# A change to a kernel

A Trainium2 kernel in raw Bass for eight cores. Each change is traced through the code before it is run; then its result is given, and at the end why.

## The kernel

This version passes the check below. Lines that stand in the diff are not repeated here, as marked.

~~~python
from contextlib import ExitStack
import concourse.bass as bass
from concourse import mybir
F32 = mybir.dt.float32
BF16 = mybir.dt.bfloat16
F32R = mybir.dt.float32r
ALU = mybir.AluOpType
ACT = mybir.ActivationFunctionType
AX = mybir.AxisListType
# ... lines 10 to 18 stand in the diff
    TILES = T // P
    DH = wkv_all.shape[3]
    REP = wq.shape[2] // DH
    HKV = 8
# ... lines 23 to 44 stand in the diff
        return sum(b <= n for b in blocks)
    def gu_count(n, m):
        return 2 * n + m + 1 if n < BY_MATRIX else BY_MATRIX + n + 1
    with ExitStack() as ctx:
        def sb(name, shape, dt=F32):
            return ctx.enter_context(nc.sbuf_tensor(name, shape, dt))
        def ps(name, shape):
            return ctx.enter_context(nc.psum_tensor(name, shape, F32))
        def sem(name):
            return ctx.enter_context(nc.semaphore(name))
        acc = sb("acc", [P, TILES, E])
        xn = sb("xn", [P, TILES, E])
        xT_hi = sb("xT_hi", [P, KB, T], F32R)
        xT_lo = sb("xT_lo", [P, KB, T], F32R)
        w_raw = sb("w_raw", [P, NBLK, MATS, E])
        gu_hi = sb("gu_hi", [P, GU_RING, 2, E], F32R)
        gu_lo = sb("gu_lo", [P, GU_RING, 2, E], F32R)
        dn_hi = sb("dn_hi", [P, DN_RING, E], F32R)
        dn_lo = sb("dn_lo", [P, DN_RING, E], F32R)
        gate = sb("gate", [P, H_RING, T])
        h_hi = sb("h_hi", [P, H_RING, T], F32R)
        h_lo = sb("h_lo", [P, H_RING, T], F32R)
# ... lines 67 to 81 stand in the diff
        total = sb("total", [P, TILES, D])
# ... lines 83 to 95 stand in the diff
        ps_y = ps("ps_y", [P, TILES, BANK])
        ps_kv = ps("ps_kv", [P, TILES, 2 * DH])
        ps_scale = ps("ps_scale", [P, BANK])
        scale_ps = ps_scale[:, 0:NBLK * SCALES].rearrange("p (n s) -> p n s", n=NBLK)
# ... lines 100 to 109 stand in the diff
            sem(s) for s in ("dn_scaled_dve", "dn_scaled_act", "dn_hi_done", "dn_lo_done"))
        wkv_hi_done, wkv_lo_done, wq_summed, wq_hi_done, wq_lo_done = (
            sem(s) for s in ("wkv_hi_done", "wkv_lo_done", "wq_summed", "wq_hi_done", "wq_lo_done"))
# ... lines 113 to 126 stand in the diff
                sp.dma_start(w_raw[:, n, GATE:UP + 1], w_all[n, :, GATE:UP + 1]).then_inc(gu_in[n], 16)
            def load_down(n):
# ... lines 129 to 145 stand in the diff
            sp.wait_ge(stored, 16 * len(OUT_PIECES))
        @block.tensor
        def _(pe):
            def warm(count):
# ... lines 150 to 201 stand in the diff
                        pe.wait_ge(freed, n - 1)
                    pe.wait_ge(gu_hi_done, gu_count(n, m))
                    parts = [(kb, w, xt) for w, xt in ((gu_hi, xT_hi), (gu_hi, xT_lo), (gu_lo, xT_hi))
                             for kb in range(KB)]
                    for i, (kb, w, xt) in enumerate(parts):
                        if i == 2 * KB:
                            pe.wait_ge(gu_lo_done, gu_count(n, m))
                        last = pe.matmul(ps_m[:, n % 2, 0:T], w[:, n % GU_RING, m, kb * P:(kb + 1) * P], xt[:, kb, :],
                                         start=(i == 0), stop=(i == len(parts) - 1))
                    last.then_inc(done, 1)
            def down_parts(n):
                hi, lo = h_hi[:, n % H_RING], h_lo[:, n % H_RING]
                w_hi, w_lo = dn_hi[:, n % DN_RING], dn_lo[:, n % DN_RING]
                return [(hi, w_hi), (hi, w_lo), (lo, w_hi)]
            def down_tile(n, t, first=False, final=False):
                for i, (h, w) in enumerate(down_parts(n)):
                    last = pe.matmul(ps_y[:, t, :], h[:, t * P:(t + 1) * P], w, start=first and i == 0,
                                     stop=final and i == 2)
                return last
            def wait_down(n):
                pe.wait_ge(dn_lo_done, n + 1)
# ... lines 223 to 229 stand in the diff
                last.then_inc(y_done, 1)
            def last_downs():
                wait_down(LAST - 1)
                down_tile(LAST - 1, 0)
                wait_down(LAST)
                down_tile(LAST, 0, final=True).then_inc(tile_done, 1)
                down_tile(LAST - 1, 1)
# ... lines 237 to 272 stand in the diff
            def matrix_hi(n, m):
                act.wait_ge(gu_scaled, gu_count(n, m))
                nc.scalar.copy(gu_hi[:, n, m], w_raw[:, n, m]).then_inc(gu_hi_done, 1)
            def gate_up_hi(n):
                act.wait_ge(gu_scaled, gu_count(n, UP))
                if n >= GU_RING:
                    act.wait_ge(u_done, n - GU_RING + 1)
                nc.scalar.copy(gu_hi[:, n % GU_RING], w_raw[:, n, GATE:UP + 1]).then_inc(gu_hi_done, 1)
            def down_scale(n):
                act.wait_ge(dn_in[n], 16)
                for j in range(KB):
                    w = w_raw[:, n, DOWN, j * P:(j + 1) * P]
                    s = DOWN * KB + j
                    last = nc.scalar.mul(w, w, scale[:, n, s:s + 1])
                last.then_inc(dn_scaled_act, 1)
            def down_hi(n):
                if n in DN_SCALED_BY_ACT:
                    act.wait_ge(dn_scaled_act, upto(DN_SCALED_BY_ACT, n))
                else:
                    act.wait_ge(dn_scaled_dve, n + 1)
# ... lines 293 to 301 stand in the diff
                    act.wait_ge(prod_done, n - H_RING + 1)
                nc.scalar.activation(gate[:, n % H_RING], ps_g[:, n % 2, 0:T], ACT.Silu).then_inc(silu_done, 1)
            def hidden_hi(n):
                act.wait_ge(prod_done, n + 1)
# ... lines 306 to 346 stand in the diff
                pool.wait_ge(gu_hi_done, gu_count(n, UP))
                nc.gpsimd.tensor_tensor(gu_lo[:, n % GU_RING], w_raw[:, n, GATE:UP + 1],
                                        gu_hi[:, n % GU_RING].bitcast(F32), ALU.subtract).then_inc(gu_lo_done, 1)
            def down_lo(n):
                pool.wait_ge(dn_hi_done, n + 1)
# ... lines 352 to 417 stand in the diff
                nc.vector.tensor_tensor(w, w, scale_operand(scale_ps[:, n], m * KB, KB), ALU.mult
                                        ).then_inc(gu_scaled, 1)
            def scale_gate_up(n):
                dve.wait_ge(gu_in[n], 16)
                w = w_raw[:, n, GATE:UP + 1].rearrange("p m (kb n) -> p (m kb) n", kb=KB)
                nc.vector.tensor_tensor(w, w, scale_operand(scale_ps[:, n], 0, 2 * KB), ALU.mult).then_inc(gu_scaled, 1)
            def scale_down(n):
                dve.wait_ge(dn_in[n], 16)
                w = by_kb(w_raw[:, n, DOWN])
                nc.vector.tensor_tensor(w, w, scale_operand(scale_ps[:, n], DOWN * KB, KB), ALU.mult
                                        ).then_inc(dn_scaled_dve, 1)
            def hidden_product(n):
                dve.wait_ge(silu_done, n + 1)
                dve.wait_ge(u_done, n + 1)
                up = ps_u[:, n % 2, 0:T]
                nc.vector.tensor_tensor(up, gate[:, n % H_RING], up, ALU.mult).then_inc(prod_done, 1)
            def hidden_lo(n):
                dve.wait_ge(hhi_done, n + 1)
                if n >= H_RING:
                    dve.wait_ge(y_done, n - H_RING + 1)
                nc.vector.tensor_tensor(h_lo[:, n % H_RING], ps_u[:, n % 2, 0:T], h_hi[:, n % H_RING].bitcast(F32),
                                        ALU.subtract).then_inc(hlo_done, 1)
            def sum_query_weights():
                dve.wait_ge(wq_in, 16)
                nc.vector.tensor_reduce(wq_sum[:], wq_raw[:].rearrange("p kb (n r) -> p kb n r", r=REP), AX.X,
# ... lines 443 to 449 stand in the diff
                ins.then_inc(att_ops, 1)
            def att_wait():
                dve.wait_ge(att_ops, att[0])
            deh = products.rearrange("p (d e h) -> p d e h", d=D, e=D)
# ... lines 454 to 461 stand in the diff
                k = ps_kv[:, t, 0:DH].rearrange("p (e h) -> p e h", e=D)
                att_op(nc.vector.tensor_tensor(deh, q.unsqueeze(2).broadcast_to([P, D, D, HKV]),
                                               k.unsqueeze(1).broadcast_to([P, D, D, HKV]), ALU.mult))
            def score_sums(t):
                att_wait()
                att_op(nc.vector.tensor_reduce(scores[:, t], deh, AX.X, ALU.add))
            def subtract_top():
                att_wait()
                att_op(nc.vector.tensor_reduce(top[:], scores[:], AX.X, ALU.max))
                att_wait()
                nc.vector.tensor_tensor(scores[:], scores[:], top[:].unsqueeze(3).broadcast_to([P, TILES, D, D]),
                                        ALU.subtract).then_inc(exp_ready, 1)
            def softmax_total():
                dve.wait_ge(exp_done, 1)
                att_op(nc.vector.tensor_reduce(total[:], scores[:], AX.X, ALU.add))
                att_wait()
                att_op(nc.vector.reciprocal(total[:], total[:]))
            def value_products(t):
                att_wait()
                v = ps_kv[:, t, DH:2 * DH].rearrange("p (e h) -> p h e", e=D)
                att_op(nc.vector.tensor_tensor(dhe, scores[:, t].unsqueeze(2).broadcast_to([P, D, HKV, D]),
                                               v.unsqueeze(1).broadcast_to([P, D, HKV, D]), ALU.mult))
            def value_sums(t):
                att_wait()
                att_op(nc.vector.tensor_reduce(att_out[:, t].rearrange("p (d h) -> p d h", d=D), dhe, AX.X, ALU.add))
            def add_attention():
                att_wait()
                o = att_out[:].rearrange("p t (d h) -> p t d h", d=D)
                att_op(nc.vector.tensor_tensor(o, o, total[:].unsqueeze(3).broadcast_to([P, TILES, D, HKV]), ALU.mult))
                att_wait()
                a = acc[:].rearrange("p t (n r) -> p t n r", r=REP)
# ... lines 493 to 530 stand in the diff
            for i, (t, cols) in enumerate(OUT_PIECES):
                dve.wait_ge(tile_done, t + 1)
                nc.vector.tensor_tensor(acc[:, t, cols], acc[:, t, cols], ps_y[:, t, cols], ALU.add
                                        ).then_inc(acc_done, 1)
def kernel(L0_attn_x, L0_attn_Wq, L0_attn_bq, L0_attn_Wk, L0_attn_bk, L0_attn_Wv, L0_attn_bv,
           L0_ffn_w1, L0_ffn_w1_scale, L0_ffn_w3, L0_ffn_w3_scale, L0_ffn_w2, L0_ffn_w2_scale):
    import numpy as np
    import concourse.bacc as bacc
    from concourse.bass_utils import run_bass_kernel_spmd
    def rows_first(w):
        n, k = w.shape
        return w.reshape(n // P, P, k // P, P).transpose(0, 3, 2, 1).reshape(n // P, P, k)
    def k_blocks(w):
        w = np.asarray(w)
        return w.reshape(w.shape[0] // P, P, -1).transpose(1, 0, 2)
    x = np.asarray(L0_attn_x)
    x_parts = x.reshape(CORES, -1, x.shape[-1])
    w1, w3, w2 = (np.asarray(w) for w in (L0_ffn_w1, L0_ffn_w3, L0_ffn_w2))
    inter, dim = w1.shape
    w_all = np.stack([rows_first(w1), rows_first(w3), w2.T.reshape(inter // P, P, dim)], axis=2)
    scales = np.concatenate([np.asarray(L0_ffn_w1_scale), np.asarray(L0_ffn_w3_scale),
# ... lines 552 to 562 stand in the diff
    in_maps = [{"x": np.ascontiguousarray(part), **shared} for part in x_parts]
    nc = bacc.Bacc("TRN2", target_bir_lowering=False, num_devices=1)
    args = [nc.dram_tensor(name, a.shape, mybir.dt.from_np(a.dtype), kind="ExternalInput").ap()
            for name, a in in_maps[0].items()]
    out = nc.dram_tensor("out", x_parts[0].shape, F32, kind="ExternalOutput").ap()
    fused_block(nc, *args, out)
    result = run_bass_kernel_spmd(nc, in_maps, core_ids=list(range(CORES)))
    return np.stack([r["out"] for r in result.results]).reshape(x.shape)
~~~

## The check

Each version is built for the chip and then run in the instruction-level simulator with its race detector on. The run must end, and the outputs must be finite and agree with the reference within bounds. A version can fail by a data race, a semaphore race, a deadlock, NaN or inf, wrong values, a read of memory that it has not written, or a refusal by the build. The simulator fills memory that was never written with NaN and refuses most reads of bytes that still belong to an earlier tile. The race detector takes semaphore waits and drains, with what follows from them, as order. Queue order serves between TensorE's matmuls and transposes, except in the row-tile case below; on another engine it does not order a compute instruction's write after an earlier compute instruction's read, whatever the distance. It also counts as data races, when nothing orders them, two engines on one PSUM bank and 32-partition quadrant, reads included; two matmuls from different row tiles of one tiling mode into one bank and quadrant; and two Pool instructions in which different Q7 cores both read or both write the same 16 partitions, the cores being counted from each operand's start partition. A wait on an engine's compute instruction covers its earlier compute instructions. Most reads of SBUF or PSUM bytes last written under another tensor's name are refused, padding included.

## Change 1, to the kernel above

~~~diff
--- before.py
+++ after.py
@@ -10,9 +10,9 @@
 CORES = 8
 P = 128
 EPS = 1e-5
-WARM_UP = 6
+WARM_UP, WARM_UP_MORE = 9, 4
 GATE, UP, DOWN = 0, 1, 2
-def fused_block(nc: bass.Bass, x, rows, wq, wkv_all, w_all, out):
+def fused_block(nc: bass.Bass, x, scales, biases, wq, wkv_all, w_all, out):
     T, E = x.shape
     NBLK, _, MATS, _ = w_all.shape
     KB = E // P
@@ -23,22 +23,21 @@
     D = DH // HKV
     SCALES = MATS * KB
     BANK = 512
-    GU_RING, DN_RING, H_RING = 4, 4, 3
+    QKV = 3 * DH
+    GU_RING, DN_RING, H_RING = 4, 4, 4
     LAST = NBLK - 1
+    BIAS_LO = 32
     BY_MATRIX = 3
     assert TILES == 2 and T <= BANK and DH == P and DH * REP == E == BANK and TILES * 2 * DH <= BANK
-    assert NBLK * SCALES <= BANK and NBLK > 8 and rows.shape == (REP, 3 * DH + NBLK * SCALES)
-    SCALE_AT = {1: [3, 4], 2: [5, 6]} | {n: [n + 4] for n in range(3, NBLK - 4)}
-    SPLIT_AT = {1: [3], 2: [4, 5]} | {n: [n + 3] for n in range(3, NBLK - 3)}
-    DN_SCALE_AT = {2: [2], 3: [3, 4], 4: [5, 6]} | {n: [n + 2] for n in range(5, NBLK - 2)}
-    DN_SPLIT_AT = {1: [0], 2: [1], 3: [2], 4: [3, 4], 5: [5, 6]} | {n: [n + 1] for n in range(6, NBLK - 1)}
+    assert NBLK * SCALES <= BANK and NBLK > 8 and biases.shape == (BIAS_LO + REP, QKV)
+    SCALE_AT = {1: [3], 2: [4], 3: [5, 6, 7]} | {n: [n + 4] for n in range(4, NBLK - 4)}
+    SPLIT_AT = {2: [3], 3: [4, 5], 4: [6], 5: [7, 8]} | {n: [n + 3] for n in range(6, NBLK - 3)}
+    DN_AT = {2: [0, 1]} | {n: [n - 1] for n in range(3, NBLK - 1)} | {NBLK - 1: [NBLK - 2, NBLK - 1]}
     DN_SCALED_BY_ACT = range(2, NBLK)
     DOWN_AT = {3: [0, 1]} | {n: [n - 2] for n in range(4, NBLK)}
-    EXP_STEP = 7
-    LN_STEPS = [("stats", 0), ("moments", 0), ("half_var", 0), ("stats", 1), ("guess", 0), ("newton", 0), ("rstd", 0),
-                ("moments", 1), ("half_var", 1), ("guess", 1), ("newton", 1), ("rstd", 1)]
+    EXP_STEP = 8
+    LN_STEPS = ["stats0", "moments0", "less_mean0", "stats1", "moments1", "var_eps", "half", "square", "newton", "rstd"]
     OUT_PIECES = [(0, slice(0, E)), (1, slice(0, E // 2)), (1, slice(E // 2, E))]
-    ROW_BQ, ROW_BKV, ROW_SCALES = slice(0, DH), slice(DH, 3 * DH), slice(3 * DH, 3 * DH + NBLK * SCALES)
     x_tiles = x.rearrange("(t p) e -> t p e", p=P)
     out_tiles = out.rearrange("(t p) e -> t p e", p=P)
     def upto(blocks, n):
@@ -67,15 +66,16 @@
         wq_raw = sb("wq_raw", [P, KB, DH * REP])
         wq_sum = sb("wq_sum", [P, KB, DH])
         wkv = sb("wkv", [P, KB, 2, DH])
-        wq_hi = sb("wq_hi", [P, KB, DH], F32R)
-        wq_lo = sb("wq_lo", [P, KB, DH], F32R)
-        wkv_hi = sb("wkv_hi", [P, KB, 2, DH], F32R)
-        wkv_lo = sb("wkv_lo", [P, KB, 2, DH], F32R)
-        row = sb("row", [REP, 3 * DH + NBLK * SCALES])
+        wqkv_hi = sb("wqkv_hi", [P, KB, 3, DH], F32R)
+        wqkv_lo = sb("wqkv_lo", [P, KB, 3, DH], F32R)
+        scale_row = sb("scale_row", [1, NBLK * SCALES])
+        bias_raw = sb("bias_raw", [BIAS_LO + REP, QKV])
+        bias_parts = sb("bias_parts", [BIAS_LO + REP, QKV], F32R)
         scale = sb("scale", [P, NBLK, SCALES])
         warm_up = sb("warm_up", [P, BANK], BF16)
         ident = sb("ident", [P, P])
         ones = sb("ones", [P, P])
+        ones_r = sb("ones_r", [BIAS_LO + REP, P], F32R)
         query = sb("query", [P, TILES, DH])
         scores = sb("scores", [P, TILES, D, D])
         top = sb("top", [P, TILES, D])
@@ -83,13 +83,10 @@
         att_out = sb("att_out", [P, TILES, DH])
         stats = sb("stats", [P, TILES, 6])
         mean_var = sb("mean_var", [P, TILES, 2])
-        half_var = sb("half_var", [P, TILES])
-        std = sb("std", [P, TILES])
-        guess = sb("guess", [P, TILES])
-        rstd = sb("rstd", [P, TILES])
-        newton = sb("newton", [P, TILES])
-        eps = sb("eps", [P, 1])
-        warm = sb("warm", [P, 2])
+        less_mean = sb("less_mean", [P, 1])
+        var_eps, half, guess, square, newton, rstd, power = (
+            sb(s, [P, TILES]) for s in ("var_eps", "half", "guess", "square", "newton", "rstd", "power"))
+        warm = sb("warm", [P, 1])
         products = wq_raw[:].rearrange("p kb n -> p (kb n)")
         ps_g = ps("ps_g", [P, 2, BANK])
         ps_u = ps("ps_u", [P, 2, BANK])
@@ -100,10 +97,13 @@
         x_in = [sem(f"x_in{t}") for t in range(TILES)]
         gu_in = [sem(f"gu_in{n}") for n in range(NBLK)]
         dn_in = [sem(f"dn_in{n}") for n in range(NBLK)]
-        rows_in, wkv_in, wq_in, stored = (sem(s) for s in ("rows_in", "wkv_in", "wq_in", "stored"))
-        warm_up_set, eps_set, ones_set, ident_set, ln_ops, sqrt_done, xn_done, t_done, xhi_done, xlo_done = (
-            sem(s) for s in ("warm_up_set", "eps_set", "ones_set", "ident_set", "ln_ops", "sqrt_done", "xn_done", "t_done",
-                             "xhi_done", "xlo_done"))
+        up0_in, scales_in, bias_in, wkv_in, wq_in, stored = (
+            sem(s) for s in ("up0_in", "scales_in", "bias_in", "wkv_in", "wq_in", "stored"))
+        warm_up_set, power_set, ones_set, ident_set, ln_ops, guessed, centred, xn_act_done, xn_dve_done, t_done = (
+            sem(s) for s in ("warm_up_set", "power_set", "ones_set", "ident_set", "ln_ops", "guessed", "centred",
+                             "xn_act_done", "xn_dve_done", "t_done"))
+        xhi_act_done, xhi_dve_done, xlo_done, ones_r_set, bias_hi_done, bias_lo_done = (
+            sem(s) for s in ("xhi_act_done", "xhi_dve_done", "xlo_done", "ones_r_set", "bias_hi_done", "bias_lo_done"))
         scale_spread, scale_copied = (sem(s) for s in ("scale_spread", "scale_copied"))
         gu_scaled, gu_hi_done, gu_lo_done = (sem(s) for s in ("gu_scaled", "gu_hi_done", "gu_lo_done"))
         dn_scaled_dve, dn_scaled_act, dn_hi_done, dn_lo_done = (
@@ -113,14 +113,13 @@
         g_done, u_done, silu_done, prod_done, hhi_done, hlo_done, y_done, tile_done, acc_done = (
             sem(s) for s in ("g_done", "u_done", "silu_done", "prod_done", "hhi_done", "hlo_done", "y_done", "tile_done",
                              "acc_done"))
-        kv_done, q_done, q_moved, att_ops, exp_ready, exp_done = (
-            sem(s) for s in ("kv_done", "q_done", "q_moved", "att_ops", "exp_ready", "exp_done"))
+        qkv_done, query_moved, kv_moved, att_ops, exp_ready, exp_done = (
+            sem(s) for s in ("qkv_done", "query_moved", "kv_moved", "att_ops", "exp_ready", "exp_done"))
         block = ctx.enter_context(nc.Block())
         def by_kb(w):
             return w.rearrange("p (kb n) -> p kb n", kb=KB)
         def scale_operand(scales_of_block, first, count):
             return scales_of_block[:, first:first + count].unsqueeze(2).broadcast_to([P, count, P])
-        KB_HALVES = (slice(0, KB // 2), slice(KB // 2, KB))
         @block.sync
         def _(sp):
             def load_gate_up(n):
@@ -129,17 +128,17 @@
                 sp.dma_start(w_raw[:, n, DOWN], w_all[n, :, DOWN]).then_inc(dn_in[n], 16)
             for t in range(TILES):
                 sp.dma_start(acc[:, t], x_tiles[t]).then_inc(x_in[t], 16)
-            sp.dma_start(row[:], rows).then_inc(rows_in, 16)
+            sp.dma_start(w_raw[:, 0, GATE], w_all[0, :, GATE]).then_inc(gu_in[0], 16)
+            sp.dma_start(w_raw[:, 0, UP], w_all[0, :, UP]).then_inc(up0_in, 16)
+            for n in range(1, 3):
+                load_gate_up(n)
             sp.dma_start(wkv[:], wkv_all).then_inc(wkv_in, 16)
-            for n in range(3):
-                load_gate_up(n)
             sp.dma_start(wq_raw[:], wq).then_inc(wq_in, 16)
-            load_down(0)
             for n in range(3, NBLK):
                 load_gate_up(n)
-                load_down(n - 2)
-            load_down(NBLK - 2)
-            load_down(NBLK - 1)
+                load_down(n - 3)
+            for n in range(NBLK - 3, NBLK):
+                load_down(n)
             for i, (t, cols) in enumerate(OUT_PIECES):
                 sp.wait_ge(acc_done, i + 1)
                 sp.dma_start(out_tiles[t][:, cols], acc[:, t, cols]).then_inc(stored, 16)
@@ -150,52 +149,46 @@
                 for _i in range(count):
                     pe.matmul(ps_g[:, 0, :], warm_up[:, 0:P], warm_up[:], start=True, stop=True)
             def transpose_tile(t):
-                pe.wait_ge(xn_done, t + 1)
                 for kb in range(KB):
-                    last = pe.transpose(ps_u[:, t, kb * P:(kb + 1) * P], xn[:, t, kb * P:(kb + 1) * P], ident[:])
+                    last = pe.transpose(ps_y[:, t, kb * P:(kb + 1) * P], xn[:, t, kb * P:(kb + 1) * P], ident[:])
                 last.then_inc(t_done, 1)
-            def key_value_bias():
-                pe.wait_ge(rows_in, 16)
+            def spread_scales():
+                pe.wait_ge(scales_in, 16)
                 pe.wait_ge(ones_set, 1)
-                pe.matmul(ps_kv[:], ones[0:REP, :], row[:, ROW_BKV].unsqueeze(1).broadcast_to([REP, TILES, 2 * DH]),
-                          start=True, stop=False)
-            def spread_scales():
-                pe.matmul(ps_scale[:, 0:NBLK * SCALES], ones[0:REP, :], row[:, ROW_SCALES], start=True, stop=True
+                pe.matmul(ps_scale[:, 0:NBLK * SCALES], ones[0:1, :], scale_row[:], start=True, stop=True
                           ).then_inc(scale_spread, 1)
-            def query_bias():
-                for t in range(TILES):
-                    pe.matmul(ps_y[:, t, 0:DH], ones[0:REP, :], row[:, ROW_BQ], start=True, stop=False)
-            def keys_values_hi(t):
+            def keys_values_queries(t):
                 cols = slice(t * P, (t + 1) * P)
-                pe.wait_ge(xhi_done, t + 1)
-                for kb in range(KB):
-                    if t == 0 and kb % 2 == 0:
-                        pe.wait_ge(wkv_hi_done, kb // 2 + 1)
-                    pe.matmul(ps_kv[:, t, :], xT_hi[:, kb, cols], wkv_hi[:, kb].rearrange("p m n -> p (m n)"),
-                              start=False, stop=False)
-                pe.wait_ge(xlo_done, t + 1)
-                for kb in range(KB):
-                    pe.matmul(ps_kv[:, t, :], xT_lo[:, kb, cols], wkv_hi[:, kb].rearrange("p m n -> p (m n)"),
-                              start=False, stop=False)
-            def keys_values_lo():
-                for half, kbs in enumerate(KB_HALVES):
-                    pe.wait_ge(wkv_lo_done, half + 1)
-                    for t in range(TILES):
-                        for kb in range(kbs.start, kbs.stop):
-                            last = pe.matmul(ps_kv[:, t, :], xT_hi[:, kb, t * P:(t + 1) * P],
-                                             wkv_lo[:, kb].rearrange("p m n -> p (m n)"), start=False,
-                                             stop=kb == KB - 1 and t == TILES - 1)
-                last.then_inc(kv_done, 1)
-            def queries(t):
-                cols = slice(t * P, (t + 1) * P)
-                parts = [(kb, a, w) for a, w in ((xT_hi, wq_hi), (xT_lo, wq_hi), (xT_hi, wq_lo)) for kb in range(KB)]
-                pe.wait_ge(wq_hi_done, 1)
+                to = ps_y[:, t, 0:QKV] if t else ps_kv[:].rearrange("p t n -> p (t n)")[:, 0:QKV]
+                pe.wait_ge(bias_lo_done, 1)
+                pe.matmul(to, ones_r[:], bias_parts[:], start=True, stop=False)
+                parts = [(kb, a, w) for a, w in ((xT_hi, wqkv_hi), (xT_lo, wqkv_hi), (xT_hi, wqkv_lo)) for kb in range(KB)]
                 for i, (kb, a, w) in enumerate(parts):
+                    if i == 0:
+                        pe.wait_ge(wkv_hi_done, 1)
+                        pe.wait_ge(wq_hi_done, 1)
                     if i == 2 * KB:
+                        pe.wait_ge(wkv_lo_done, 1)
                         pe.wait_ge(wq_lo_done, 1)
-                    last = pe.matmul(ps_y[:, t, 0:DH], a[:, kb, cols], w[:, kb, :], start=False,
+                    last = pe.matmul(to, a[:, kb, cols], w[:, kb].rearrange("p m n -> p (m n)"), start=False,
                                      stop=(i == len(parts) - 1))
-                last.then_inc(q_done, 1)
+                last.then_inc(qkv_done, 1)
+            def first_gate_up():
+                pe.wait_ge(xhi_act_done, 1)
+                pe.wait_ge(xhi_dve_done, 1)
+                for p, (w, xt) in enumerate(((gu_hi, xT_hi), (gu_hi, xT_lo), (gu_lo, xT_hi))):
+                    for m, ps_m, done in ((GATE, ps_g, g_done), (UP, ps_u, u_done)):
+                        if p == 0:
+                            pe.wait_ge(gu_hi_done, gu_count(0, m))
+                        if p == 1 and m == GATE:
+                            pe.wait_ge(xlo_done, TILES)
+                        if p == 2:
+                            pe.wait_ge(gu_lo_done, gu_count(0, m))
+                        for kb in range(KB):
+                            last = pe.matmul(ps_m[:, 0, 0:T], w[:, 0, m, kb * P:(kb + 1) * P], xt[:, kb, :],
+                                             start=(p == 0 and kb == 0), stop=(p == 2 and kb == KB - 1))
+                        if p == 2:
+                            last.then_inc(done, 1)
             def gate_up(n):
                 for m, ps_m, done, freed in ((GATE, ps_g, g_done, silu_done), (UP, ps_u, u_done, hlo_done)):
                     if n >= 2:
@@ -223,7 +216,7 @@
                 pe.wait_ge(hlo_done, n + 1)
             def down(n):
                 if n == 0:
-                    pe.wait_ge(q_moved, 1)
+                    pe.wait_ge(kv_moved, 1)
                 wait_down(n)
                 for t in range(TILES):
                     last = down_tile(n, t, first=n == 0)
@@ -237,36 +230,43 @@
                 down_tile(LAST, 1, final=True).then_inc(tile_done, 1)
             pe.wait_ge(warm_up_set, 1)
             warm(WARM_UP)
-            key_value_bias()
+            spread_scales()
+            warm(WARM_UP_MORE)
             pe.wait_ge(ident_set, 1)
+            pe.wait_ge(xn_dve_done, 1)
+            transpose_tile(1)
+            pe.wait_ge(xn_act_done, 1)
             transpose_tile(0)
-            spread_scales()
-            query_bias()
-            warm(2)
-            transpose_tile(1)
-            for t in range(TILES):
-                keys_values_hi(t)
-            keys_values_lo()
-            for n in range(NBLK):
+            first_gate_up()
+            for n in range(1, NBLK):
                 gate_up(n)
                 if n == 2:
                     for t in range(TILES):
-                        queries(t)
+                        keys_values_queries(t)
                 for earlier in DOWN_AT.get(n, []):
                     down(earlier)
             last_downs()
         @block.scalar
         def _(act):
-            def square_root(t):
-                act.wait_ge(ln_ops, LN_STEPS.index(("moments", t)) + 1)
-                nc.scalar.activation(std[:, t:t + 1], mean_var[:, t, 1:2], ACT.Sqrt, bias=eps[:]).then_inc(sqrt_done, 1)
-            def key_value_weights_hi(half):
+            def centre():
+                act.wait_ge(ln_ops, LN_STEPS.index("less_mean0") + 1)
+                nc.scalar.activation(xn[:, 0], acc[:, 0], ACT.Identity, bias=less_mean[:]).then_inc(centred, 1)
+            def normalize():
+                act.wait_ge(centred, 1)
+                act.wait_ge(ln_ops, LN_STEPS.index("rstd") + 1)
+                nc.scalar.mul(xn[:, 0], xn[:, 0], rstd[:, 0:1]).then_inc(xn_act_done, 1)
+            def bias_hi():
+                act.wait_ge(bias_in, 16)
+                nc.scalar.copy(bias_parts[:], bias_raw[:]).then_inc(bias_hi_done, 1)
+            def key_value_weights_hi():
                 act.wait_ge(wkv_in, 16)
-                kbs = KB_HALVES[half]
-                nc.scalar.copy(wkv_hi[:, kbs], wkv[:, kbs]).then_inc(wkv_hi_done, 1)
+                nc.scalar.copy(wqkv_hi[:, :, 0:2], wkv[:]).then_inc(wkv_hi_done, 1)
+            def query_weights_hi():
+                act.wait_ge(wq_summed, 1)
+                nc.scalar.copy(wqkv_hi[:, :, 2], wq_sum[:]).then_inc(wq_hi_done, 1)
             def x_hi(t):
-                act.wait_ge(t_done, t + 1)
-                nc.scalar.copy(xT_hi[:, :, t * P:(t + 1) * P], by_kb(ps_u[:, t, :])).then_inc(xhi_done, 1)
+                act.wait_ge(t_done, 1)
+                nc.scalar.copy(xT_hi[:, :, t * P:(t + 1) * P], by_kb(ps_y[:, t, :])).then_inc(xhi_act_done, 1)
             def copy_scales():
                 act.wait_ge(scale_spread, 1)
                 nc.scalar.copy(scale[:], scale_ps).then_inc(scale_copied, 1)
@@ -293,9 +293,13 @@
                 if n >= DN_RING:
                     act.wait_ge(y_done, n - DN_RING + 1)
                 nc.scalar.copy(dn_hi[:, n % DN_RING], w_raw[:, n, DOWN]).then_inc(dn_hi_done, 1)
-            def move_queries():
-                act.wait_ge(q_done, TILES)
-                nc.scalar.copy(query[:], ps_y[:, :, 0:DH]).then_inc(q_moved, 1)
+            def move_queries_keys_values():
+                act.wait_ge(qkv_done, TILES)
+                both = ps_kv[:].rearrange("p t n -> p (t n)")
+                nc.scalar.copy(query[:, 0], both[:, 2 * DH:QKV]).then_inc(query_moved, 1)
+                nc.scalar.copy(query[:, 1], ps_y[:, 1, 2 * DH:QKV]).then_inc(query_moved, 1)
+                act.wait_ge(query_moved, TILES)
+                nc.scalar.copy(ps_kv[:, 1], ps_y[:, 1, 0:2 * DH]).then_inc(kv_moved, 1)
             def silu(n):
                 act.wait_ge(g_done, n + 1)
                 if n >= H_RING:
@@ -306,41 +310,40 @@
                 if n >= H_RING:
                     act.wait_ge(y_done, n - H_RING + 1)
                 nc.scalar.copy(h_hi[:, n % H_RING], ps_u[:, n % 2, 0:T]).then_inc(hhi_done, 1)
-            act.wait_ge(eps_set, 1)
-            nc.scalar.activation(warm[:, 0:1], eps[:], ACT.Sqrt, bias=eps[:])
-            for t in range(TILES):
-                square_root(t)
-            key_value_weights_hi(0)
-            x_hi(0)
-            key_value_weights_hi(1)
+            act.dma_start(scale_row[:], scales).then_inc(scales_in, 16)
+            act.dma_start(bias_raw[:], biases).then_inc(bias_in, 16)
+            act.wait_ge(power_set, 1)
+            nc.scalar.activation(warm[:], power[:, 0:1], ACT.Silu)
+            bias_hi()
+            centre()
             copy_scales()
+            normalize()
             x_hi(1)
-            matrix_hi(0, GATE)
-            nc.scalar.activation(warm[:, 1:2], eps[:], ACT.Silu)
-            matrix_hi(0, UP)
-            matrix_hi(1, GATE)
-            matrix_hi(1, UP)
+            for n, m in ((0, GATE), (0, UP), (1, GATE), (1, UP)):
+                matrix_hi(n, m)
             for n in range(NBLK):
                 silu(n)
                 if n == 0:
                     matrix_hi(2, GATE)
-                    matrix_hi(2, UP)
-                    act.wait_ge(wq_summed, 1)
-                    nc.scalar.copy(wq_hi[:], wq_sum[:]).then_inc(wq_hi_done, 1)
+                if n == 2:
+                    query_weights_hi()
                 for later in SPLIT_AT.get(n, [])[:1]:
                     gate_up_hi(later)
                 if n == EXP_STEP:
                     act.wait_ge(exp_ready, 1)
                     nc.scalar.activation(scores[:], scores[:], ACT.Exp, scale=float(D) ** -0.5).then_inc(exp_done, 1)
-                for later in DN_SPLIT_AT.get(n, []):
-                    down_hi(later)
                 hidden_hi(n)
+                if n == 0:
+                    matrix_hi(2, UP)
+                    key_value_weights_hi()
                 if n == 2:
-                    move_queries()
+                    move_queries_keys_values()
+                for b in DN_AT.get(n, []):
+                    if b in DN_SCALED_BY_ACT:
+                        down_scale(b)
+                    down_hi(b)
                 for later in SPLIT_AT.get(n, [])[1:]:
                     gate_up_hi(later)
-                for later in DN_SCALE_AT.get(n, []):
-                    down_scale(later)
         @block.gpsimd
         def _(pool):
             def gate_up_lo(n):
@@ -352,66 +355,81 @@
                 nc.gpsimd.tensor_tensor(dn_lo[:, n % DN_RING], w_raw[:, n, DOWN], dn_hi[:, n % DN_RING].bitcast(F32),
                                         ALU.subtract).then_inc(dn_lo_done, 1)
             nc.gpsimd.memset(warm_up[:], 0.0).then_inc(warm_up_set, 1)
-            nc.gpsimd.memset(eps[:], EPS).then_inc(eps_set, 1)
+            nc.gpsimd.memset(power[:], -0.5).then_inc(power_set, 1)
             nc.gpsimd.memset(ones[:], 1.0).then_inc(ones_set, 1)
             pool.wait_ge(ones_set, 1)
             nc.gpsimd.affine_select(ident[:], ones[:], pattern=[[-1, P]], base=0, channel_multiplier=1,
                                     compare_op=ALU.is_equal, fill=0.0).then_inc(ident_set, 1)
-            pool.wait_ge(xn_done, TILES)
-            for half, kbs in enumerate(KB_HALVES):
-                pool.wait_ge(wkv_hi_done, half + 1)
-                nc.gpsimd.tensor_tensor(wkv_lo[:, kbs], wkv[:, kbs], wkv_hi[:, kbs].bitcast(F32), ALU.subtract
-                                        ).then_inc(wkv_lo_done, 1)
+            nc.gpsimd.tensor_copy(ones_r[:], ones[0:BIAS_LO + REP, :]).then_inc(ones_r_set, 1)
+            pool.wait_ge(ln_ops, LN_STEPS.index("var_eps") + 1)
+            pool.wait_ge(power_set, 1)
+            nc.gpsimd.tensor_tensor(guess[:], var_eps[:], power[:], ALU.pow).then_inc(guessed, 1)
+            pool.wait_ge(xn_dve_done, 1)
+            pool.wait_ge(bias_hi_done, 1)
+            low = bias_parts[BIAS_LO:BIAS_LO + REP]
+            nc.gpsimd.tensor_tensor(low, bias_raw[BIAS_LO:BIAS_LO + REP], low.bitcast(F32), ALU.subtract
+                                    ).then_inc(bias_lo_done, 1)
+            pool.wait_ge(bias_lo_done, 1)
             for n in range(BY_MATRIX):
                 for m in (GATE, UP):
                     pool.wait_ge(gu_hi_done, gu_count(n, m))
                     nc.gpsimd.tensor_tensor(gu_lo[:, n, m], w_raw[:, n, m], gu_hi[:, n, m].bitcast(F32), ALU.subtract
                                             ).then_inc(gu_lo_done, 1)
+            pool.wait_ge(wkv_hi_done, 1)
+            nc.gpsimd.tensor_tensor(wqkv_lo[:, :, 0:2], wkv[:], wqkv_hi[:, :, 0:2].bitcast(F32), ALU.subtract
+                                    ).then_inc(wkv_lo_done, 1)
             for n in range(NBLK):
                 for later in SPLIT_AT.get(n, [])[:1]:
                     gate_up_lo(later)
-                for later in DN_SPLIT_AT.get(n, []):
-                    down_lo(later)
+                for b in DN_AT.get(n, []):
+                    down_lo(b)
                 for later in SPLIT_AT.get(n, [])[1:]:
                     gate_up_lo(later)
         @block.vector
         def _(dve):
-            def layernorm_step(what, t):
-                def after(*steps):
-                    dve.wait_ge(ln_ops, max(LN_STEPS.index((step, t)) + 1 for step in steps))
-                one = slice(t, t + 1)
-                if what == "stats":
-                    dve.wait_ge(x_in[t], 16)
-                    step = nc.vector.bn_stats(stats[:, t], acc[:, t])
-                elif what == "moments":
-                    after("stats")
-                    step = nc.vector.bn_aggr(mean_var[:, t], stats[:, t])
-                elif what == "half_var":
-                    after("moments")
-                    step = nc.vector.tensor_scalar(half_var[:, one], mean_var[:, t, 1:2], EPS, -0.5, ALU.add, ALU.mult)
-                elif what == "guess":
-                    dve.wait_ge(sqrt_done, t + 1)
-                    step = nc.vector.reciprocal(guess[:, one], std[:, one])
-                elif what == "newton":
-                    after("half_var", "guess")
-                    step = nc.vector.tensor_scalar(newton[:, one], guess[:, one], guess[:, one], half_var[:, one],
-                                                   ALU.mult, ALU.mult)
-                elif what == "rstd":
-                    after("newton")
-                    step = nc.vector.tensor_scalar(rstd[:, one], newton[:, one], 1.5, guess[:, one], ALU.add, ALU.mult)
-                step.then_inc(ln_ops, 1)
-            def normalize(t):
-                dve.wait_ge(ln_ops, LN_STEPS.index(("rstd", t)) + 1)
-                nc.vector.tensor_scalar(xn[:, t], acc[:, t], mean_var[:, t, 0:1], rstd[:, t:t + 1],
-                                        ALU.subtract, ALU.mult).then_inc(xn_done, 1)
+            def layernorm():
+                def behind(*steps):
+                    dve.wait_ge(ln_ops, max(LN_STEPS.index(step) + 1 for step in steps))
+                dve.wait_ge(x_in[0], 16)
+                nc.vector.bn_stats(stats[:, 0], acc[:, 0]).then_inc(ln_ops, 1)
+                behind("stats0")
+                nc.vector.bn_aggr(mean_var[:, 0], stats[:, 0]).then_inc(ln_ops, 1)
+                behind("moments0")
+                nc.vector.tensor_scalar(less_mean[:], mean_var[:, 0, 0:1], -1.0, None, ALU.mult).then_inc(ln_ops, 1)
+                dve.wait_ge(x_in[1], 16)
+                nc.vector.bn_stats(stats[:, 1], acc[:, 1]).then_inc(ln_ops, 1)
+                behind("stats1")
+                nc.vector.bn_aggr(mean_var[:, 1], stats[:, 1]).then_inc(ln_ops, 1)
+                behind("moments1")
+                nc.vector.tensor_scalar(var_eps[:], mean_var[:, :, 1], EPS, None, ALU.add).then_inc(ln_ops, 1)
+                behind("var_eps")
+                nc.vector.tensor_scalar(half[:], var_eps[:], -0.5, None, ALU.mult).then_inc(ln_ops, 1)
+                dve.wait_ge(guessed, 1)
+                nc.vector.tensor_tensor(square[:], guess[:], guess[:], ALU.mult).then_inc(ln_ops, 1)
+                behind("half", "square")
+                nc.vector.tensor_tensor(newton[:], square[:], half[:], ALU.mult).then_inc(ln_ops, 1)
+                behind("newton")
+                nc.vector.scalar_tensor_tensor(rstd[:], newton[:], 1.5, guess[:], ALU.add, ALU.mult).then_inc(ln_ops, 1)
+            def normalize():
+                dve.wait_ge(ln_ops, LN_STEPS.index("rstd") + 1)
+                nc.vector.tensor_scalar(xn[:, 1], acc[:, 1], mean_var[:, 1, 0:1], rstd[:, 1:2],
+                                        ALU.subtract, ALU.mult).then_inc(xn_dve_done, 1)
+            def x_hi(t):
+                dve.wait_ge(t_done, 2)
+                nc.vector.tensor_copy(xT_hi[:, :, t * P:(t + 1) * P], by_kb(ps_y[:, t, :])).then_inc(xhi_dve_done, 1)
             def x_lo(t):
-                dve.wait_ge(xhi_done, t + 1)
+                if t:
+                    dve.wait_ge(xhi_act_done, 1)
+                else:
+                    dve.wait_ge(xhi_dve_done, 1)
                 cols = slice(t * P, (t + 1) * P)
-                nc.vector.tensor_tensor(xT_lo[:, :, cols], by_kb(ps_u[:, t, :]), xT_hi[:, :, cols].bitcast(F32),
+                nc.vector.tensor_tensor(xT_lo[:, :, cols], by_kb(ps_y[:, t, :]), xT_hi[:, :, cols].bitcast(F32),
                                         ALU.subtract).then_inc(xlo_done, 1)
             def scale_matrix(n, m):
                 if m == GATE:
                     dve.wait_ge(gu_in[n], 16)
+                elif n == 0:
+                    dve.wait_ge(up0_in, 16)
                 if n == 0 and m == GATE:
                     dve.wait_ge(scale_copied, 1)
                 w = by_kb(w_raw[:, n, m])
@@ -443,7 +461,8 @@
                                         ALU.add).then_inc(wq_summed, 1)
             def query_weights_lo():
                 dve.wait_ge(wq_hi_done, 1)
-                nc.vector.tensor_tensor(wq_lo[:], wq_sum[:], wq_hi[:].bitcast(F32), ALU.subtract).then_inc(wq_lo_done, 1)
+                nc.vector.tensor_tensor(wqkv_lo[:, :, 2], wq_sum[:], wqkv_hi[:, :, 2].bitcast(F32), ALU.subtract
+                                        ).then_inc(wq_lo_done, 1)
             att = [0]
             def att_op(ins):
                 att[0] += 1
@@ -454,8 +473,7 @@
             dhe = products.rearrange("p (d h e) -> p d h e", d=D, h=HKV)
             def key_products(t):
                 if t == 0:
-                    dve.wait_ge(kv_done, 1)
-                    dve.wait_ge(q_moved, 1)
+                    dve.wait_ge(kv_moved, 1)
                 else:
                     att_wait()
                 q = query[:, t].rearrange("p (d h) -> p d h", d=D)
@@ -493,38 +511,44 @@
                 att_op(nc.vector.tensor_tensor(a, a, att_out[:].unsqueeze(3).broadcast_to([P, TILES, DH, REP]),
                                                ALU.add))
             after_step = {
-                0: [query_weights_lo, lambda: scale_down(0)],
-                1: [lambda: scale_down(1)],
-                2: [lambda: key_products(0)],
-                3: [lambda: score_sums(0)],
-                4: [lambda: key_products(1)],
-                5: [lambda: score_sums(1)],
-                6: [subtract_top],
-                7: [softmax_total],
-                8: [lambda: value_products(0)],
+                3: [lambda: key_products(0)],
+                4: [lambda: score_sums(0)],
+                5: [lambda: key_products(1)],
+                6: [lambda: score_sums(1)],
+                7: [subtract_top],
+                8: [softmax_total, lambda: value_products(0)],
                 9: [lambda: value_sums(0)],
                 10: [lambda: value_products(1)],
                 11: [lambda: value_sums(1)],
                 12: [add_attention],
             }
-            for what, t in LN_STEPS:
-                layernorm_step(what, t)
-                if (what, t) == ("rstd", 0):
-                    normalize(0)
-            normalize(1)
+            layernorm()
+            normalize()
+            scale_matrix(0, GATE)
+            x_hi(0)
+            scale_matrix(0, UP)
+            x_lo(1)
             x_lo(0)
-            scale_matrix(0, GATE)
-            x_lo(1)
-            for n, m in ((0, UP), (1, GATE), (1, UP), (2, GATE), (2, UP)):
+            for n, m in ((1, GATE), (1, UP), (2, GATE)):
                 scale_matrix(n, m)
-            sum_query_weights()
             for n in range(NBLK):
+                if n == 2:
+                    query_weights_lo()
                 hidden_product(n)
-                for later in SCALE_AT.get(n, [])[:1]:
-                    scale_gate_up(later)
+                if n == 0:
+                    scale_matrix(2, UP)
+                if n > 3:
+                    for later in SCALE_AT.get(n, []):
+                        scale_gate_up(later)
                 hidden_lo(n)
-                for later in SCALE_AT.get(n, [])[1:]:
-                    scale_gate_up(later)
+                if n == 1:
+                    sum_query_weights()
+                if n == 2:
+                    scale_down(0)
+                    scale_down(1)
+                if n <= 3:
+                    for later in SCALE_AT.get(n, []):
+                        scale_gate_up(later)
                 for piece in after_step.get(n, []):
                     piece()
             att_wait()
@@ -552,11 +576,12 @@
                              np.asarray(L0_ffn_w2_scale).T], axis=1)
     bq, bk, bv = (np.asarray(b).reshape(-1) for b in (L0_attn_bq, L0_attn_bk, L0_attn_bv))
     kv = bk.size
-    rows = np.zeros((bq.size // kv, 3 * kv + scales.size), np.float32)
-    rows[:, :kv] = bq.reshape(kv, -1).T
-    rows[0, kv:] = np.concatenate([bk, bv, scales.reshape(-1)])
+    biases = np.zeros((32 + bq.size // kv, 3 * kv), np.float32)
+    for first in (0, 32):
+        biases[first, :2 * kv] = np.concatenate([bk, bv])
+        biases[first:first + bq.size // kv, 2 * kv:] = bq.reshape(kv, -1).T
     shared = {
-        "rows": rows, "wq": k_blocks(L0_attn_Wq), "wkv_all": np.stack([k_blocks(L0_attn_Wk), k_blocks(L0_attn_Wv)], axis=2),
+        "scales": scales.reshape(1, -1), "biases": biases, "wq": k_blocks(L0_attn_Wq), "wkv_all": np.stack([k_blocks(L0_attn_Wk), k_blocks(L0_attn_Wv)], axis=2),
         "w_all": w_all,
     }
     shared = {name: np.ascontiguousarray(a) for name, a in shared.items()}
~~~

### Trace

1. Hunks in order.
 - Constants: WARM_UP 9 plus 4, H_RING 3 to 4, new step tables, LN_STEPS of ten names, EXP_STEP 8.
 - SBUF: fused `wqkv_hi/lo`, `scale_row`, `bias_raw`, `bias_parts` and `ones_r` on 36 partitions, new layernorm vectors.
 - Semaphores: `up0_in`, `scales_in`, `bias_in`, `guessed`, `centred`, split xn/xhi, `qkv_done`, `query_moved`, `kv_moved`.
 - SP: block 0 gate and up load separately; downs move one step later.
 - PE: transposes go to `ps_y`; fused QKV; block 0 has its own gate/up routine.
 - ACT: centres and normalizes tile 0, moves QKV, loads two small inputs.
 - Pool: `pow`, bias remainder, kv remainder.
 - DVE: new layernorm, `x_hi(0)`, reordered scaling and attention.
 - Host: `scales` and `biases` arrays.

2. Layernorm. `ln_ops` is raised only by DVE, in list order: less_mean0 is 3, var_eps 6, half 7, square 8, newton 9, rstd 10. `centre` waits for 3, and DVE has already waited for `x_in[0]`, so `acc[:, 0]` is present. Pool waits for 6 and for `power_set`, then writes `guess`. DVE waits for `guessed` before square. The result is (1.5 - 0.5·v·g²)·g, a Newton step on v^-0.5. ACT waits for `centred` and 10 before its in-place multiply, giving (x - mean)·rstd. `rstd` reads `guess`, which the earlier wait covers. `ALU.pow` between two SBUF tensors on Pool has a legal memory placement; the Trainium skill does not say which ALU ops Pool takes.

3. Does the start at partition 32 put different Pool cores on one group? `low` spans partitions 32 to 35, so core 0 serves what core 2 serves in full-width instructions. Before it, `pool.wait_ge(xn_dve_done, 1)` follows rstd, which follows `guessed`; that covers `guess` and every earlier Pool instruction, the `ones_r` copy included. After it, `pool.wait_ge(bias_lo_done, 1)` precedes the next subtraction. Both sides are closed.

4. Bias values. The host fills all 36 rows through `np.zeros`, with equal data at rows 0..3 and 32..35. ACT rounds all rows, and Pool replaces the upper four with raw minus rounded. The sum over ones gives hi plus lo. `bq.reshape(kv, -1).T` spreads REP query biases over four rows, which matches the reduced `wq_sum`. Both matmul operands start at partition 0, with 36 rows and N = 384. `ones_r` is an earlier Pool instruction than the one that raises `bias_lo_done`.

5. PSUM at the start. Transposes of tile 1 fill `ps_y` bank 1 and raise `t_done` to 1; tile 0 fills bank 0 and raises it to 2. ACT `x_hi(1)` waits for 1, DVE `x_hi(0)` for 2. `x_lo(1)` waits for `xhi_act_done`, so ACT and DVE do not share bank 1. `x_lo(0)` waits for its own engine's copy. PE waits for `xlo_done` at 2 in `first_gate_up`, before the later QKV write to `ps_y[:, 1]`. The scale bank goes from PE to ACT by `scale_spread`, then to DVE by `scale_copied`.

6. QKV storage. Tile 0 occupies flat columns 0..383 of `ps_kv`; queries sit at 256..383, inside `ps_kv[:, 1]`. Could the later copy into `ps_kv[:, 1]` destroy them? Both query copies raise `query_moved`, and `act.wait_ge(query_moved, TILES)` stands before that write. DVE and `down(0)` both wait for `kv_moved`. The columns are K, V, Q in weights, bias and reads alike.

7. First trips. `gu_scaled` and `gu_hi_done` follow (0,G),(0,U),(1,G),(1,U),(2,G),(2,U), counts 1..6. DVE's fifth precedes `hidden_product(0)`; the sixth follows it. ACT does `silu(0)`, (2,G), `hidden_hi(0)`, then (2,U), so neither blocks the other. `up0_in` guards the separate upload of block 0.

8. Step 2. DVE sums queries after `hidden_lo(1)`. ACT runs `silu(2)`, `query_weights_hi`, then `gate_up_hi(3)`, whose count 7 came from DVE at step 1. DVE takes `query_weights_lo`, then the product. PE needs the kv remainder, which Pool makes before its loop, and both query parts. ACT runs `hidden_hi(2)` before waiting for `qkv_done`, so `hidden_lo(2)` does not wait on it. DVE scales downs 0 and 1 after `hidden_lo(2)`; ACT then splits them. No cycle.

9. Middle and end. Splits are 3 at 2; 4,5 at 3; 6 at 4; 7,8 at 5; then n+3. Scales are 3 at 1; 4 at 2; 5,6,7 at 3; 8 at 4; each precedes its split. `gate_up_hi(8)` at step 5 waits for `u_done` 5, which gate_up(4) supplies. `hidden_hi(4)` waits for `y_done` 1, given by `down(0)` after `gate_up(3)`. `down_hi(4)` at step 5 needs the same value. The last step splits NBLK-2 and NBLK-1; the latter needs `y_done` NBLK-4, which PE has reached through its lag of two. Loads cover 0..NBLK-4, then the last three.

10. Attention. The products overwrite `wq_raw` only after DVE waited for `wq_hi_done`, which follows `wq_summed`. Exp at ACT step 8 waits for the subtraction at DVE step 7; DVE needs its result only after `hidden_lo(8)`.

11. PSUM is full at 2+2+2+1+1 = 8 banks. SBUF grows by 3072 bytes for H_RING, by 768+3072+512-2304 = 2048 for rows when NBLK is 16, and by a few small vectors. NBLK is not printed. With 16 blocks the sum is w_raw 98304, activations 16384, gu 32768, dn 16384, hidden 12288, wq_raw/sum/wkv 14336, wqkv 12288, scale row and scale 1536, biases 3072, warm_up 1024, three constants 1536, attention 4352, small 128: 214400 bytes. The 208 KiB that the Trainium skill's SBUF page calls usable is 212992. At 15 blocks or fewer it fits; at 16 it would not, if the scratch is reserved. `add_attention` at step 12 requires at least 13 blocks. The printed lines do not settle the count.

12. Weighing. Ordering, counts and values close everywhere traced. The riskiest new access is the write over the queries in `ps_kv[:, 1]`, closed by `act.wait_ge(query_moved, TILES)`. The open risk is SBUF space, which would be a build refusal, with `pow` on Pool behind it. The forecast is a pass, held with moderate confidence.

Verdict before the run: it passes the check (chance of passing: 62 in 100).

### Result

The version passed the check. It also gave the right result on a Trainium2 chip.

## Why change 1 passed

A near version failed with a data race:

~~~text
RaceCondition: Serialization hazard (Pool instruction with Q7 core 0 reading SBUF partitions 32-47 then Pool instruction with Q7 core 2 reading SBUF partitions 32-47): the earlier instruction is Pool instruction #12 and engine Pool is only synchronized with Pool instructions through #11 when the current instruction issues; two Q7 cores both reading, or both writing, the same 16 SBUF partitions at the same time can corrupt data and hang the Pool engine (seen on trn2 hardware). Make the Pool engine wait for the earlier instruction's completion before it issues the current one.
Earlier instruction:
[cut]
~~~

From that version to this one:

~~~diff
--- before.py
+++ after.py
@@ -370,4 +370,5 @@
             nc.gpsimd.tensor_tensor(low, bias_raw[BIAS_LO:BIAS_LO + REP], low.bitcast(F32), ALU.subtract
                                     ).then_inc(bias_lo_done, 1)
+            pool.wait_ge(bias_lo_done, 1)
             for n in range(BY_MATRIX):
                 for m in (GATE, UP):
~~~

The fragile place is Pool's bias remainder. `low = bias_parts[BIAS_LO:BIAS_LO + REP]` starts at partition 32. Counted from that start, core 0 serves partitions that core 2 serves in the full-width subtraction that follows. In this version `pool.wait_ge(bias_lo_done, 1)`, placed right after the remainder, makes Pool wait for its completion before the `gu_lo` loop.

The near version lacks only that wait. Its message has core 0 and then core 2 reading partitions 32-47, with Pool synchronized only through #11 while the earlier instruction is #12. The message is cut before it names the pair, but the code fixes it: only the `low` subtraction has operands that start at partition 32, and the next Pool instruction is the first full-width `gu_lo` subtraction. The remaining wait there, `pool.wait_ge(gu_hi_done, gu_count(n, m))`, follows ACT and DVE work and says nothing of the remainder.

On the other side, `pool.wait_ge(xn_dve_done, 1)` depends through `rstd` on `guessed`, so the full-width `pow` and everything before it are complete. The rule is stated by the check and the message. The GPSIMD page supports its base: consecutive Pool instructions are no barrier between cores.

The trace in hindsight. The forecast was right. Step 3 decided it: it found the core overlap at partition 32 and closed both sides, the later one with the very wait that the near version lacks. Step 12 named the `ps_kv[:, 1]` write as the riskiest access instead, though that place is also closed by `act.wait_ge(query_moved, TILES)`.

Step 11 rested on a supposed block count, since NBLK is not printed; its sum of 214400 recounts correctly for 16 blocks. The pass settles both open doubts, space and `ALU.pow` on Pool: the build accepted them, and the chip run was right.

To carry over. When a Pool instruction starts at a non-zero partition, count its cores from that start and look for a wait on completion both before and after it, against full-width Pool neighbours. A wait on another engine's semaphore serves only if its chain includes the Pool instruction in question or a later Pool compute instruction.
